# A change to a kernel

A Trainium2 kernel in raw Bass. Each change is traced through the code before it is run; then its result is given, and at the end why.

## The inputs

From the reference program:

~~~python
kernel_name = 'mk_prb_d1_jaxref_r8_17d8d5'
_drawn_inputs = setup_inputs
def setup_inputs(seed: int=0):
    np.random.seed(seed)
    _w = jnp.asarray
    def _L0_attn_setup():
        import jax, jax.numpy as jnp
        import numpy as np
        D_MODEL = 128
        NUM_HEADS = 16
        D_HEAD = 64
        N_CTX = 256
        BATCH = 4
        NEG_INF = -10000000000.0
        key = jax.random.key(seed)
        k1, k2, k3, k4, k5 = jax.random.split(key, 5)
        s = 1.0 / np.sqrt(D_MODEL).astype(np.float32)
        x = jax.random.normal(k1, (BATCH, N_CTX, D_MODEL), dtype=jnp.float32)
        W_K = jax.random.normal(k2, (NUM_HEADS, D_HEAD, D_MODEL), dtype=jnp.float32) * s
        W_Q = jax.random.normal(k3, (NUM_HEADS, D_HEAD, D_MODEL), dtype=jnp.float32) * s
        W_V = jax.random.normal(k4, (NUM_HEADS, D_HEAD, D_MODEL), dtype=jnp.float32) * s
        W_O = jax.random.normal(k5, (D_MODEL, NUM_HEADS * D_HEAD), dtype=jnp.float32) * s
        return {'x': x, 'W_K': W_K, 'W_Q': W_Q, 'W_V': W_V, 'W_O': W_O}
    _L0_attn_in = _L0_attn_setup()
    def _L0_ffn_setup():
        import jax, jax.numpy as jnp
        import numpy as np
        NUM_EXPERTS_TOTAL = 9
        TOP_K = 2
        key = jax.random.key(seed)
        k0, k1, k2, k3, k4 = jax.random.split(key, 5)
        B, S, H, I = (2, 256, 128, 352)
        E = NUM_EXPERTS_TOTAL
        x = jax.random.normal(k0, (B, S, H), dtype=jnp.float32)
        Wr = jax.random.normal(k1, (H, E), dtype=jnp.float32) * 0.02
        Wg = jax.random.normal(k2, (E, H, I), dtype=jnp.float32) * 0.02
        Wu = jax.random.normal(k3, (E, H, I), dtype=jnp.float32) * 0.02
        Wd = jax.random.normal(k4, (E, I, H), dtype=jnp.float32) * 0.02
        return {'x': x, 'Wr': Wr, 'Wg': Wg, 'Wu': Wu, 'Wd': Wd}
    _L0_ffn_in = _L0_ffn_setup()
    _d = {'L0_attn_x': _L0_attn_in['x'], 'L0_attn_W_K': _L0_attn_in['W_K'], 'L0_attn_W_Q': _L0_attn_in['W_Q'], 'L0_attn_W_V': _L0_attn_in['W_V'], 'L0_attn_W_O': _L0_attn_in['W_O'], 'L0_ffn_Wr': _L0_ffn_in['Wr'], 'L0_ffn_Wg': _L0_ffn_in['Wg'], 'L0_ffn_Wu': _L0_ffn_in['Wu'], 'L0_ffn_Wd': _L0_ffn_in['Wd']}
    _x0 = _d['L0_attn_x']
    _d['L0_attn_x'] = jax.random.normal(jax.random.fold_in(jax.random.key(seed), 1), (2, 1024, 128), dtype=_x0.dtype)
    del _x0
    return _d
def setup_inputs(seed=0):
    import zlib
    import numpy as np
    out = dict(_drawn_inputs(seed))
    spreads = {}
    factors = {'L0_ffn_Wr': 8.0, 'L0_ffn_Wg': 8.0, 'L0_ffn_Wu': 8.0, 'L0_ffn_Wd': 8.0}
    for name, (base, spread) in spreads.items():
        noise = np.random.default_rng([zlib.crc32(name.encode()), seed]).standard_normal(out[name].shape)
        drawn = base * np.exp(spread * noise) if base else spread * noise
        out[name] = jnp.asarray(drawn.astype(out[name].dtype))
    for name, factor in factors.items():
        out[name] = (out[name] * factor).astype(out[name].dtype)
    return out
~~~

## The kernel

This version passes the check below. Parts that the changes do not touch are left out, as marked.

~~~python
from contextlib import ExitStack
import concourse.bass as bass
from concourse import mybir
ALU = mybir.AluOpType
ACT = mybir.ActivationFunctionType
AX_X = mybir.AxisListType.X
F32 = mybir.dt.float32
F32R = mybir.dt.float32r
BF16 = mybir.dt.bfloat16
P = 128
EPS = 1e-5
MASKED = -1e30
# ... lines 13 to 24 left out
):
    BATCH, S, D = x.shape
    HEADS, DH, _ = W_K.shape
    E, _, I = Wg.shape
    T = BATCH * S
    TT = T // P
    QT = S // P
    BLK = 512
    TB = T // BLK
    TPB = BLK // P
    QB = S // BLK
    PAIRS = HEADS // 2
    MT = -(-I // P)
    IP = MT * P
    ILAST = I - (MT - 1) * P
# ... lines 40 to 44 left out
    def wait(eng, sem, value):
        if not isinstance(value, int) or value > 0:
            eng.wait_ge(sem, value)
    with ExitStack() as ctx:
        def sb(name, shape, dt=F32, stack=None):
            return (stack or ctx).enter_context(nc.sbuf_tensor(name, shape, dt))
# ... lines 51 to 54 left out
        ps_big = psum("ps_big", [P, 2, 2 * BLK])
        ps_mid = psum("ps_mid", [P, 2, BLK])
        ps_z = psum("ps_z", [P, BLK])
        ps_misc = psum("ps_misc", [P, BLK])
        x_tok = sb("x_tok", [P, TT, D])
        xT_hi = sb("xT_hi", [P, T], F32R)
        xT_lo = sb("xT_lo", [P, T], F32R)
        acc = sb("acc", [P, T])
        ident = sb("ident", [P, P])
        ident_bf = sb("ident_bf", [P, P], BF16)
        causal_bf = sb("causal_bf", [P, P], BF16)
# ... lines 66 to 71 stand in the diff
        std = sb("std", [P, TT], stack=moe)
        rstd = sb("rstd", [P, TT], stack=moe)
        xn = sb("xn", [P, TT, D], stack=moe)
        xT = sb("xT", [P, T], stack=moe)
        wr_sb = sb("wr_sb", [P, E], stack=moe)
        rank = sb("rank", [P, TT, E], stack=moe)
        logit = sb("logit", [P, TT, E], stack=moe)
        prob = sb("prob", [P, TT, E], stack=moe)
        left = sb("left", [P, TT, E], stack=moe)
        pick = sb("pick", [P, 2, TT, E], stack=moe)
        vote = sb("vote", [P, TT, E], stack=moe)
        top = sb("top", [P, 4, TT], stack=moe)
        cw = sb("cw", [P, TT, E], stack=moe)
        cwT = sb("cwT", [E, T], stack=moe)
        raw_g = [sb(f"raw_g{j}", [P, I], stack=moe) for j in range(3)]
        raw_u = [sb(f"raw_u{j}", [P, I], stack=moe) for j in range(3)]
        raw_d = [sb(f"raw_d{j}", [P, MT, D], stack=moe) for j in range(3)]
        g_hi = [sb(f"g_hi{j}", [P, IP], F32R, moe) for j in range(3)]
        g_lo = [sb(f"g_lo{j}", [P, IP], F32R, moe) for j in range(3)]
        u_hi = [sb(f"u_hi{j}", [P, IP], F32R, moe) for j in range(3)]
        u_lo = [sb(f"u_lo{j}", [P, IP], F32R, moe) for j in range(3)]
        d_hi = [sb(f"d_hi{j}", [P, MT, D], F32R, moe) for j in range(3)]
        d_lo = [sb(f"d_lo{j}", [P, MT, D], F32R, moe) for j in range(3)]
        cw_bc = [sb(f"cw_bc{j}", [P, T], stack=moe) for j in range(3)]
        silu = [sb(f"silu{j}", [P, BLK], stack=moe) for j in range(2)]
        hid = [sb(f"hid{j}", [P, BLK], stack=moe) for j in range(2)]
        hid_hi = [sb(f"hid_hi{j}", [P, BLK], F32R, moe) for j in range(2)]
# ... lines 99 to 114 stand in the diff
        z_low = sb("z_low", [P, BLK])
        z_sum = [sb(f"z_sum{j}", [P, BLK]) for j in range(QB)]
        z_hi = [sb(f"z_hi{j}", [P, BLK], F32R) for j in range(QB)]
        z_lo = [sb(f"z_lo{j}", [P, BLK], F32R) for j in range(QB)]
        neg_max = sb("neg_max", [P, 4 * QT])
        den = sb("den", [P, 4 * QT])
        rden = sb("rden", [P, 4 * QT])
        x_in = sem("x_in"); wr_in = sem("wr_in"); qkv_in = sem("qkv_in"); o_in = sem("o_in")
        raw_in = [sem(f"raw_in{j}") for j in range(3)]
# ... lines 124 to 127 left out
        xT_ready = sem("xT_ready"); xT_copied = sem("xT_copied"); xhi_done = sem("xhi_done"); xlo_done = sem("xlo_done")
        logit_ready = sem("logit_ready"); shifted = sem("shifted"); exped = sem("exped")
        cw_done = sem("cw_done"); cwT_ready = sem("cwT_ready"); cwT_copied = sem("cwT_copied")
        whi_done = sem("whi_done"); wlo_done = sem("wlo_done")
        gate_ready = sem("gate_ready"); up_ready = sem("up_ready"); silu_done = sem("silu_done")
        hid_done = sem("hid_done"); hidhi_done = sem("hidhi_done"); hidlo_done = sem("hidlo_done")
        down_done = sem("down_done"); y_scaled = sem("y_scaled"); y_added = sem("y_added")
        pads_zero = sem("pads_zero")
        proj_filled = sem("proj_filled"); proj_copied = sem("proj_copied"); proj_split = sem("proj_split")
        stacked = sem("stacked")
        s_ready = sem("s_ready"); max_done = sem("max_done"); exp_done = sem("exp_done")
        rden_done = sem("rden_done"); normed = sem("normed")
        t_ready = sem("t_ready"); pT_copied = sem("pT_copied"); pT_split = sem("pT_split")
        z_ready = sem("z_ready"); z_moved = sem("z_moved"); z_summed = sem("z_summed")
# ... lines 142 to 148 stand in the diff
        BPI = 3 * TB
        ITER = E // 3
        YBUF = 2
        DOWN_LAG = 2
        UPH = 2 * QT
        AHEAD = 3
        GROUPS = [t // TPB + 1 for t in range(QT)]
        GPH = sum(GROUPS)
# ... lines 157 to 162 stand in the diff
        OUT_SLOT = [UPH, UPH + 5]
        SPLIT = [n for n in PROJ if n[0] != "v"]
        assert max(PROJ_SLOT.values()) < UPH <= min(OUT_SLOT)
        STACKS = 8
        def proj_count(p, k):
            return len(PROJ_FIRST) + len(PROJ) * p + k + 1
        def split_count(p, k):
            return 7 + len(SPLIT) * p + sum(n[0] != "v" for n in PROJ[:k + 1])
        def slot_plan(first, last):
            plan = {s: [] for s in range(-1, 3 * UPH)}
            for b in (-1, 0, 1):
                events = [(PROJ_SLOT[PROJ[k]], ("proj", k)) for k in range(9 * b, 9 * b + 9) if b >= 0 and not (last and b == 1)]
                for j in range(QB):
                    for h in range(2):
                        for at, k0, k1 in PV_SLOTS[j]:
# ... lines 178 to 202 left out
        def _(sp):
            sp.dma_start(x_tok[:], x_tiles).then_inc(x_in, 16)
            sp.dma_start(wr_sb[:], Wr).then_inc(wr_in, 16)
            def load_expert(e, j):
                pick_e = (lambda w: w[e]) if isinstance(e, int) else (lambda w: w[bass.ds(e, 1)].rearrange("a r c -> (a r) c"))
                sp.dma_start(raw_g[j][:], pick_e(Wg)).then_inc(raw_in[j], 16)
                sp.dma_start(raw_u[j][:], pick_e(Wu)).then_inc(raw_in[j], 16)
                wd = pick_e(Wd)
                sp.dma_start(raw_d[j][:, 0:MT - 1, :], wd[0:(MT - 1) * P].rearrange("(m r) c -> r m c", r=P)).then_inc(raw_in[j], 16)
                sp.dma_start(raw_d[j][0:ILAST, MT - 1, :], wd[(MT - 1) * P:I]).then_inc(raw_in[j], 16)
# ... lines 213 to 215 left out
            def load_qkv(p):
                for m, w in enumerate(w_pairs):
                    src = w[p] if isinstance(p, int) else w[bass.ds(p, 1)].rearrange("a r d -> (a r) d")
                    sp.dma_start(raw_qkv[:, m, :], src).then_inc(qkv_in, 16)
            def load_o(p):
                src = W_O[:, p * P:(p + 1) * P] if isinstance(p, int) else W_O[:, bass.ds(p * P, P)]
                sp.dma_start(raw_o[:], src).then_inc(o_in, 16)
            def stack(p, b):
                k_q1, k_k1 = (1, 3) if b == 1 else (11, 13)
                before = p if b == 1 else p - 1
                wait(sp, proj_split, split_count(before, k_q1))
                for h in range(2):
                    rows = slice(DH * h, DH * (h + 1))
                    for part in range(2):
                        sp.dma_start(q_st[b][h][DH * part:DH * (part + 1), :].bitcast(F32),
                                     q_parts[rows, part, :].bitcast(F32)).then_inc(stacked, 16)
                wait(sp, proj_split, split_count(before, k_k1))
                for h in range(2):
                    rows = slice(DH * h, DH * (h + 1))
# ... lines 235 to 249 stand in the diff
                    sp.wait_ge(wlo_done, 3 * it + j + 1)
# ... lines 251 to 257 stand in the diff
                    load_qkv(p + 1)
                stack(p, 1)
                if not last:
                    wait(sp, proj_filled, proj_count(p, 8))
                    load_o(p + 1)
                    stack(p + 1, 0)
# ... lines 264 to 267 left out
            for g in range(TB):
                sp.wait_ge(out_made, g + 1)
                sp.dma_start(out_tiles[:, g * TPB:(g + 1) * TPB, :], x_tok[:, g * TPB:(g + 1) * TPB, :]).then_inc(out_sent, 16)
            sp.wait_ge(out_sent, 16 * TB)
        @block.gpsimd
        def _(pool):
            pool.memset(ident[:], 0.0).then_inc(pool_order, 1)
# ... lines 275 to 294 left out
            pool.memset(acc[:], 0.0).then_inc(y_added, YBUF)
            def split_expert(e, j):
                pool.wait_ge(whi_done, 4 * e + 4)
                pool.tensor_tensor(g_lo[j][:, 0:I], raw_g[j][:], g_hi[j][:, 0:I].bitcast(F32), ALU.subtract)
                pool.tensor_tensor(u_lo[j][:, 0:I], raw_u[j][:], u_hi[j][:, 0:I].bitcast(F32), ALU.subtract)
                pool.tensor_tensor(d_lo[j][:, 0:MT - 1, :], raw_d[j][:, 0:MT - 1, :], d_hi[j][:, 0:MT - 1, :].bitcast(F32), ALU.subtract)
                pool.tensor_tensor(d_lo[j][0:ILAST, MT - 1, :], raw_d[j][0:ILAST, MT - 1, :],
                                   d_hi[j][0:ILAST, MT - 1, :].bitcast(F32), ALU.subtract).then_inc(wlo_done, 1)
            split_expert(0, 0)
            def experts(it, last):
                for k in range(BPI):
                    pool.wait_ge(y_scaled, YBUF + BPI * it + k + 1)
                    blk = slice((k % TB) * BLK, (k % TB + 1) * BLK)
                    pool.tensor_tensor(acc[:, blk], acc[:, blk], y_sc[k % YBUF][:], ALU.add).then_inc(y_added, 1)
# ... lines 309 to 313 left out
            pool.wait_ge(y_added, YBUF + E * TB)
# ... lines 315 to 317 left out
            last.then_inc(pads_zero, 1)
            def norm(p, n):
# ... lines 320 to 323 left out
                pool.tensor_tensor(rows, rows, col.to_broadcast([P, width]), ALU.mult).then_inc(normed, 1)
            def split_z(p, b, j):
                pool.wait_ge(zhi_done, o_count(p, b, j))
                pool.tensor_tensor(z_lo[j][:], z_sum[j][:], z_hi[j][:].bitcast(F32), ALU.subtract).then_inc(zlo_done, 1)
# ... lines 328 to 333 left out
            def iteration(p, first, last):
                plan = slot_plan(first, last)
                for s in range(2 * UPH):
# ... lines 337 to 339 left out
                    elif not last:
# ... lines 341 to 343 left out
            with pool.Fori(1, PAIRS - 1) as p:
                iteration(p, False, False)
            iteration(PAIRS - 1, False, True)
            for s in range(2 * UPH - 1, 3 * UPH):
# ... lines 348 to 354 stand in the diff
                act.wait_ge(xT_ready, g + 1)
                blk = slice(g * BLK, (g + 1) * BLK)
                nc.scalar.activation(xT[:, blk], xT_bank[g], ACT.Copy).then_inc(xT_copied, 1)
# ... lines 358 to 370 stand in the diff
            def experts(it, last):
                for n in range(UPI + 1):
                    if n < UPI:
                        act.wait_ge(gate_ready, UPI * it + n + 1)
                        if n >= 2:
                            act.wait_ge(hid_done, UPI * it + n - 1)
                        nc.scalar.activation(silu[n % 2][:], ps_big[:, n % 2, 0:BLK], ACT.Silu).then_inc(silu_done, 1)
                    if n >= 1:
                        m = n - 1
                        act.wait_ge(hid_done, UPI * it + m + 1)
                        if m >= 2:
                            act.wait_ge(down_done, UPI * it + m - 1)
                        nc.scalar.activation(hid_hi[m % 2][:], hid[m % 2][:], ACT.Copy).then_inc(hidhi_done, 1)
# ... lines 384 to 389 left out
            def exp(p, n):
# ... lines 391 to 394 left out
                else:
                    wait(act, t_ready, group_count(p - 1, n - 4 + 2 * UPH))
                nc.scalar.activation(probs[n % 4][:, 0:width], ps_big[:, n % 2, off:off + width], ACT.Exp,
                                     bias=neg_max[:, n:n + 1], accum_out=den[:, n:n + 1]).then_inc(exp_done, 1)
            def copy_probs(p, n):
                head, i = divmod(n, QT)
                j = i // TPB
                if i % TPB == 0:
                    wait(act, z_ready, z_count(p, head // 2, head % 2, j) - 2)
                for g in range(GROUPS[i]):
                    count = group_count(p, n) - GROUPS[i] + g + 1
                    tiles = min(TPB, i + 1 - g * TPB)
                    bank = (head * GPH + sum(GROUPS[:i]) + g) % 2
                    act.wait_ge(t_ready, count)
# ... lines 409 to 436 stand in the diff
                nc.scalar.activation(z_low[DH * h:DH * (h + 1), :], ps_z[other, :], ACT.Copy).then_inc(z_moved, 1)
            def copy_z(p, b, j):
                act.wait_ge(z_summed, z_count(p, b, 1, j))
                wait(act, o_ready, o_count(p, b, j) - 2)
                nc.scalar.activation(z_hi[j][:], z_sum[j][:], ACT.Copy).then_inc(zhi_done, 1)
            def copy_others(p, events):
                for kind, arg in events:
                    if kind == "z":
                        b, h, j = arg
                        move_z(p if b >= 0 else p - 1, b % 2, h, j)
                    if kind == "zz":
                        b, j = arg
# ... lines 449 to 456 stand in the diff
                plan = slot_plan(first, last)
                for s in range(2 * UPH):
                    copy_others(p, plan[s - 1])
                    copy_probs(p, s)
# ... lines 461 to 463 left out
                    elif not last:
# ... lines 465 to 472 left out
        def _(dve):
            order = [0]
            def then(ins):
# ... lines 476 to 481 stand in the diff
            then(ins)
# ... lines 483 to 488 stand in the diff
                nc.vector.tensor_scalar(xn[:, t, :], x_tok[:, t, :], meanvar[:, t, 0:1], rstd[:, t:t + 1],
                                        ALU.subtract, ALU.mult).then_inc(xn_done, 1)
            for g in range(TB):
                dve.wait_ge(xhi_done, g + 1)
                blk = slice(g * BLK, (g + 1) * BLK)
                nc.vector.tensor_tensor(xT_lo[:, blk], xT_bank[g], xT_hi[:, blk].bitcast(F32), ALU.subtract).then_inc(xlo_done, 1)
            def spread(col):
                return col.unsqueeze(2).to_broadcast([P, TT, E])
            dve.wait_ge(logit_ready, 1)
            logits = ps_misc[:, 0:TT * E].rearrange("p (t e) -> p t e", e=E)
            then(nc.vector.reduce_max(top[:, 0, :], logits, AX_X))
            nc.vector.tensor_tensor(logit[:], logits, spread(top[:, 0, :]), ALU.subtract).then_inc(shifted, 1)
# ... lines 501 to 503 left out
            for c in range(2):
                then(nc.vector.reduce_max(top[:, c, :], now[:], AX_X))
                then(nc.vector.tensor_tensor(vote[:], now[:], spread(top[:, c, :]), ALU.is_equal))
                then(nc.vector.tensor_tensor(vote[:], vote[:], rank[:], ALU.mult))
                then(nc.vector.reduce_max(top[:, 2, :], vote[:], AX_X))
                then(nc.vector.tensor_tensor(pick[:, c], vote[:], spread(top[:, 2, :]), ALU.is_equal))
                if c == 0:
                    then(nc.vector.scalar_tensor_tensor(out=left[:], in0=pick[:, 0], scalar=-2.0, in1=prob[:],
                                                        op0=ALU.mult, op1=ALU.add))
                    now = left
            then(nc.vector.tensor_tensor(top[:, 3, :], top[:, 0, :], top[:, 1, :], ALU.add))
            then(nc.vector.reciprocal(top[:, 2, :], top[:, 3, :]))
            then(nc.vector.tensor_tensor(vote[:], pick[:, 0], pick[:, 1], ALU.add))
# ... lines 517 to 522 stand in the diff
                        dve.wait_ge(silu_done, UPI * it + n + 1)
                        dve.wait_ge(up_ready, UPI * it + n + 1)
                        if n >= 2:
                            dve.wait_ge(hidlo_done, UPI * it + n - 1)
                        nc.vector.tensor_tensor(hid[n % 2][:], ps_big[:, n % 2, BLK:2 * BLK], silu[n % 2][:], ALU.mult).then_inc(hid_done, 1)
                    if 1 <= n <= UPI:
                        m = n - 1
                        dve.wait_ge(hidhi_done, UPI * it + m + 1)
                        if m >= 2:
                            dve.wait_ge(down_done, UPI * it + m - 1)
                        nc.vector.tensor_tensor(hid_lo[m % 2][:], hid[m % 2][:], hid_hi[m % 2][:].bitcast(F32), ALU.subtract).then_inc(hidlo_done, 1)
                    if n >= 5 and (n - 5) % 3 == 0:
                        k = (n - 5) // 3
                        if k % TB == 0:
                            dve.wait_ge(cw_in[k // TB], 16 * it + 16)
                        dve.wait_ge(down_done, UPI * it + MT * (k + 1))
                        dve.wait_ge(y_added, BPI * it + k + 1)
                        blk = slice((k % TB) * BLK, (k % TB + 1) * BLK)
                        nc.vector.tensor_tensor(y_sc[k % YBUF][:], ps_mid[:, k % 2, :], cw_bc[k // TB][:, blk], ALU.mult).then_inc(y_scaled, 1)
            with dve.Fori(0, ITER) as it:
                experts(it)
            def row_max(p, n):
                off, width, _ = score_cols(n % QT)
# ... lines 546 to 551 left out
            def split_probs(p, n):
                head, i = divmod(n, QT)
                j = i // TPB
                for g in range(GROUPS[i]):
                    count = group_count(p, n) - GROUPS[i] + g + 1
                    tiles = min(TPB, i + 1 - g * TPB)
                    bank = (head * GPH + sum(GROUPS[:i]) + g) % 2
                    dve.wait_ge(pT_copied, count)
# ... lines 560 to 588 stand in the diff
                rows = slice(DH * h, DH * (h + 1))
                nc.vector.tensor_tensor(z_sum[j][rows, :], ps_z[rows, :], z_low[rows, :], ALU.add).then_inc(z_summed, 1)
            def add_o(p, b, j):
                dve.wait_ge(o_ready, o_count(p, b, j))
                blk = slice(b * S + j * BLK, b * S + (j + 1) * BLK)
                nc.vector.tensor_tensor(acc[:, blk], ps_misc[:, :], acc[:, blk], ALU.add).then_inc(o_added, 1)
            def split_others(p, events):
                for kind, arg in events:
                    if kind == "z":
                        b, h, j = arg
                        sum_z(p if b >= 0 else p - 1, b % 2, h, j)
                    if kind == "proj":
                        split_proj(p, arg, 1 - arg // 9)
# ... lines 602 to 609 stand in the diff
            recip(0, 0)
            def iteration(p, first, last):
                plan = slot_plan(first, last)
                for s in range(2 * UPH):
# ... lines 614 to 616 left out
                    elif not last:
# ... lines 618 to 621 left out
                    elif not last:
# ... lines 623 to 631 left out
            for g in range(TB):
                dve.wait_ge(acc_turned, g + 1)
                tiles = slice(g * TPB, (g + 1) * TPB)
                nc.vector.tensor_tensor(x_tok[:, tiles, :], xT_bank[g].rearrange("p (t d) -> p t d", t=TPB),
                                        x_tok[:, tiles, :], ALU.add).then_inc(out_made, 1)
        @block.tensor
        def _(pe):
            def product(dst, w, m, start=True, stop=True):
# ... lines 640 to 646 stand in the diff
                if t % TPB == TPB - 1:
                    ins.then_inc(xT_ready, 1)
            pe.wait_ge(wr_in, 16)
            for t in range(TT):
# ... lines 651 to 663 stand in the diff
                        j, tb, mt = n // UPE, n % UPE // MT, n % MT
                        if n % UPE == 0:
                            pe.wait_ge(wlo_done, 3 * it + j + 1)
                        if n >= 2:
                            pe.wait_ge(hid_done, UPI * it + n - 1)
                        cols, blk = slice(mt * P, (mt + 1) * P), slice(tb * BLK, (tb + 1) * BLK)
                        xs = (xT_hi[:, blk], xT_lo[:, blk])
                        product(ps_big[:, n % 2, 0:BLK], (g_hi[j][:, cols], g_lo[j][:, cols]), xs).then_inc(gate_ready, 1)
                        product(ps_big[:, n % 2, BLK:2 * BLK], (u_hi[j][:, cols], u_lo[j][:, cols]), xs).then_inc(up_ready, 1)
                    if n >= DOWN_LAG:
                        m = n - DOWN_LAG
                        j, k, mt = m // UPE, m // MT, m % MT
                        pe.wait_ge(hidlo_done, UPI * it + m + 1)
                        if mt == 0:
                            pe.wait_ge(y_scaled, BPI * it + k + 1)
                        ins = product(ps_mid[:, k % 2, :], (d_hi[j][:, mt, :], d_lo[j][:, mt, :]),
                                      (hid_hi[m % 2][:], hid_lo[m % 2][:]), start=mt == 0, stop=mt == MT - 1)
# ... lines 681 to 687 stand in the diff
                    pe.wait_ge(stacked, 16 * STACKS * (2 * p + half + 1))
                wait(pe, exp_done, unit_count(p, n) - 2)
                off, width, parts = score_cols(i)
                diag = off + width - P
                w = q_st[half][h][:, i * P:(i + 1) * P]
                for c0, c1 in parts:
# ... lines 694 to 697 left out
                    for part in range(2):
                        ins = nc.tensor.matmul(ps_big[:, n % 2, c0:c1], w, k_st[half][h][:, part, c0 - off:c1 - off],
                                               start=part == 0 and not masked, stop=part == 1, skip_group_check=True)
                ins.then_inc(s_ready, 1)
            def turn_probs(p, n):
                head, i = divmod(n, QT)
                pe.wait_ge(normed, unit_count(p, n))
                for g in range(GROUPS[i]):
                    count = group_count(p, n) - GROUPS[i] + g + 1
                    bank = (head * GPH + sum(GROUPS[:i]) + g) % 2
                    wait(pe, pT_split, count - 2)
                    for c in range(min(TPB, i + 1 - g * TPB)):
                        kt = g * TPB + c
                        ins = nc.tensor.transpose(ps_mid[:, bank, c * P:(c + 1) * P], probs[n % 4][:, kt * P:(kt + 1) * P], ident[:])
                    ins.then_inc(t_ready, 1)
            def probs_v(p, b, h, j, k0, k1):
                if k0 == 0:
                    pe.wait_ge(pT_split, group_count(p, b * UPH + h * QT + TPB * (j + 1) - 1))
                    wait(pe, z_summed, z_count(p, b, h, j) - 1)
                if k0 == 0 and h == 0 and j == 0:
                    k = 17 if b == 0 else 7
                    pe.wait_ge(proj_split, split_count(p if b else p - 1, k))
                tiles = TPB * (j + 1)
                for kt in range(k0, k1):
                    c0 = min(max(kt - TPB * j, 0), TPB - 2) * P
                    w = v_st[b][:, kt, h, :, :].rearrange("p a c -> p (a c)")
                    nc.tensor.matmul(ps_z[:, c0:BLK], w, pT_hi[j][:, kt, c0:BLK], start=kt == 0, stop=False, skip_group_check=True)
                    ins = nc.tensor.matmul(ps_z[:, c0:BLK], w, pT_lo[j][:, kt, c0:BLK], start=False, stop=kt == tiles - 1, skip_group_check=True)
                if k1 == tiles:
                    ins.then_inc(z_ready, 1)
            last_misc = []
            def misc_free():
                if last_misc:
                    s, value = last_misc.pop()
                    wait(pe, s, value)
            def project(p, k, half_next):
                name = PROJ[k]
# ... lines 735 to 761 stand in the diff
                    pe.wait_ge(proj_split, split_count(p, 8))
                product(ps_misc[:, :], (wo_hi[:], wo_lo[:]), (z_hi[j][:], z_lo[j][:])).then_inc(o_ready, 1)
                last_misc.append((o_added, o_count(p, b, j)))
            def others(p, events):
                for kind, arg in events:
                    if kind == "pv":
                        b, *rest = arg
                        probs_v(p if b >= 0 else p - 1, b % 2, *rest)
                    if kind == "proj":
                        project(p, arg, 1 - arg // 9)
# ... lines 772 to 782 stand in the diff
                for s in range(2 * UPH):
                    turn_probs(p, s)
                    n = s + AHEAD
                    if n < 2 * UPH:
                        scores(p, n)
                    elif not last:
# ... lines 789 to 797 left out
            for t in range(TT):
                ins = nc.tensor.transpose(xT_bank[t // TPB][:, (t % TPB) * P:(t % TPB + 1) * P], acc[:, t * P:(t + 1) * P], ident[:])
                if t % TPB == TPB - 1:
                    ins.then_inc(acc_turned, 1)
# ... lines 802 to 804 left out
def kernel(**inputs):
# ... lines 806 to 811 left out
    for name in _INS:
        a = _np.ascontiguousarray(inputs[name])
        arrays[f"in_{name}_dram"] = a
        args.append(nc.dram_tensor(f"in_{name}_dram", a.shape, _mybir.dt.from_np(a.dtype), kind="ExternalInput").ap())
    for i, (shape, dtype) in enumerate(_OUTS):
        dt = _mybir.dt.from_np(_np.dtype(dtype))
        args.append(nc.dram_tensor(f"out_{i}_dram", shape, dt, kind="ExternalOutput").ap())
# ... lines 819 to 822 left out
~~~

## The check

Each version is built for the chip and then run in the instruction-level simulator with its race detector on. The run must end, and the outputs must be finite and agree with the reference within bounds. A version can fail by a data race, a semaphore race, a deadlock, NaN or inf, wrong values, a read of memory that it has not written, or a refusal by the build. The simulator fills memory that was never written with NaN and refuses most reads of bytes that still belong to an earlier tile.

## Change 1, to the kernel above

~~~diff
--- before.py
+++ after.py
@@ -66,6 +66,18 @@
         eps_col = sb("eps_col", [P, 1])
         raw_qkv = sb("raw_qkv", [P, 3, D])
         raw_o = sb("raw_o", [P, P])
+        def q_stack(b):
+            return [sb(f"q_st{b}{h}", [P, S], F32R) for h in range(2)]
+        def k_stack(b):
+            return [sb(f"k_st{b}{h}", [P, 2, S], F32R) for h in range(2)]
+        def v_stack(b):
+            return sb(f"v_st{b}", [P, QT, 2, 2, DH], F32R)
+        w_hi = sb("w_hi", [P, 3, P], F32R)
+        w_lo = sb("w_lo", [P, 3, P], F32R)
+        q_parts = sb("q_parts", [P, 2, S], F32R)
+        k_parts = sb("k_parts", [P, 2, S], F32R)
+        vT = sb("vT", [P, S])
+        q_st, k_st, v_st = [q_stack(0)], [k_stack(0)], [v_stack(0)]
         moe = ExitStack()
         stats = sb("stats", [P, TT, 6], stack=moe)
         meanvar = sb("meanvar", [P, TT, 2], stack=moe)
@@ -99,16 +111,11 @@
         hid_lo = [sb(f"hid_lo{j}", [P, BLK], F32R, moe) for j in range(2)]
         y_sc = [sb(f"y_sc{j}", [P, BLK], stack=moe) for j in range(2)]
         moe.close()
-        w_hi = sb("w_hi", [P, 3, P], F32R)
-        w_lo = sb("w_lo", [P, 3, P], F32R)
         wo_hi = sb("wo_hi", [P, D], F32R)
         wo_lo = sb("wo_lo", [P, D], F32R)
-        q_parts = sb("q_parts", [P, 2, S], F32R)
-        k_parts = sb("k_parts", [P, 2, S], F32R)
-        vT = sb("vT", [P, S])
-        q_st = [[sb(f"q_st{b}{h}", [P, S], F32R) for h in range(2)] for b in range(2)]
-        k_st = [[sb(f"k_st{b}{h}", [P, 2, S], F32R) for h in range(2)] for b in range(2)]
-        v_st = [sb(f"v_st{b}", [P, QT, 2, 2, DH], F32R) for b in range(2)]
+        q_st.append(q_stack(1))
+        k_st.append(k_stack(1))
+        v_st.append(v_stack(1))
         probs = [sb(f"probs{j}", [P, S]) for j in range(4)]
         pT_hi = [sb(f"pT_hi{j}", [P, TPB * (j + 1), BLK], F32R) for j in range(QB)]
         pT_lo = [sb(f"pT_lo{j}", [P, TPB * (j + 1), BLK], F32R) for j in range(QB)]
@@ -142,7 +149,7 @@
         zhi_done = sem("zhi_done"); zlo_done = sem("zlo_done")
         o_ready = sem("o_ready"); o_added = sem("o_added")
         acc_turned = sem("acc_turned"); out_made = sem("out_made")
-        cwT_bank = [ps_mid[:, 0, :], ps_mid[:, 1, :], ps_z[:, :], ps_misc[:, :]]
+        cwT_bank = [ps_mid[:, 1, :], ps_misc[:, :]] * 2
         xT_bank = [ps_big[:, g // 2, (g % 2) * BLK:(g % 2 + 1) * BLK] for g in range(TB)]
         UPE = TB * MT
         UPI = 3 * UPE
@@ -157,6 +164,8 @@
         PROJ = ["q0", "q1", "k0", "k1", "v0", "v1", "t0", "t1", "wo",
                 "wqkv", "q0", "q1", "k0", "k1", "v0", "v1", "t0", "t1"]
         PROJ_FIRST = PROJ[9:]
+        FIRST_BANK = {"wqkv": ps_z[:, :], "q0": xT_bank[0], "q1": xT_bank[1], "k0": xT_bank[2], "k1": xT_bank[3],
+                      "v0": ps_z[:, :], "v1": ps_mid[:, 0, :], "t0": ps_z[:, :], "t1": ps_mid[:, 0, :]}
         PROJ_SLOT = {"wqkv": 1, "q0": 2, "q1": 3, "k0": 5, "k1": 6, "v0": 7, "v1": 9, "t0": 10, "t1": 11, "wo": 12}
         PV_SLOTS = [[(5, 0, 4)], [(8, 0, 3), (9, 3, 6), (10, 6, 8)]]
         SUM_SLOT = [UPH - 2, UPH + 3]
@@ -235,15 +244,16 @@
                     for copy in range(2):
                         sp.dma_start(k_st[b][h][DH * copy:DH * (copy + 1), :, :].bitcast(F32),
                                      k_parts[rows, :, :].bitcast(F32)).then_inc(stacked, 16)
+            load_qkv(0)
             for e in range(3):
                 load_expert(e, e)
-            load_qkv(0)
             load_o(0)
             sp.wait_ge(cwT_copied, TB)
             sp.dma_start(cw_dram, cwT[:]).then_inc(cw_out, 16)
             sp.wait_ge(cw_out, 16)
             for e in range(3):
                 load_cw(e, e)
+            stack(0, 0)
             with sp.Fori(0, ITER - 1) as it:
                 for j in range(3):
                     nxt = sp.snap(3 * it + j + 3)
@@ -251,7 +261,6 @@
                     load_expert(nxt, j)
                     sp.wait_ge(y_scaled, YBUF + 12 * it + 4 * (j + 1))
                     load_cw(nxt, j)
-            stack(0, 0)
             def iteration(p, last):
                 if not last:
                     wait(sp, proj_filled, proj_count(p - 1, 9))
@@ -348,7 +357,37 @@
                 split_others(PAIRS - 1, slot_plan(False, True)[s])
         @block.scalar
         def _(act):
+            def split_expert(e, j, count):
+                act.wait_ge(raw_in[j], 64 * count)
+                nc.scalar.activation(g_hi[j][:, 0:I], raw_g[j][:], ACT.Copy).then_inc(whi_done, 1)
+                nc.scalar.activation(u_hi[j][:, 0:I], raw_u[j][:], ACT.Copy).then_inc(whi_done, 1)
+                nc.scalar.activation(d_hi[j][:, 0:MT - 1, :], raw_d[j][:, 0:MT - 1, :], ACT.Copy).then_inc(whi_done, 1)
+                nc.scalar.activation(d_hi[j][0:ILAST, MT - 1, :], raw_d[j][0:ILAST, MT - 1, :], ACT.Copy).then_inc(whi_done, 1)
+            def copy_proj(p, k, half, b_next, bank=ps_misc[:, :]):
+                name = PROJ[k]
+                act.wait_ge(proj_filled, proj_count(p, k))
+                if name == "wqkv":
+                    nc.scalar.activation(w_hi[:, 0, :], bank[:, 0:P], ACT.Copy, scale=DH ** -0.5)
+                    ins = nc.scalar.activation(w_hi[:, 1:3, :], bank[:, P:3 * P].rearrange("p (m r) -> p m r", m=2), ACT.Copy)
+                elif name == "wo":
+                    ins = nc.scalar.activation(wo_hi[:], bank[:, 0:P], ACT.Copy)
+                elif name[0] in "qk":
+                    c = int(name[1])
+                    if name == "q0":
+                        wait(act, stacked, 16 * STACKS * half)
+                    dst = q_parts if name[0] == "q" else k_parts
+                    ins = nc.scalar.activation(dst[:, 0, c * BLK:(c + 1) * BLK], bank, ACT.Copy)
+                elif name[0] == "v":
+                    c = int(name[1])
+                    ins = nc.scalar.activation(vT[:, c * BLK:(c + 1) * BLK], bank, ACT.Copy)
+                else:
+                    c = int(name[1])
+                    ins = nc.scalar.activation(v_st[b_next][:, c * TPB:(c + 1) * TPB, :, 0, :],
+                                               bank.rearrange("p (t h c) -> p t h c", t=TPB, h=2), ACT.Copy)
+                ins.then_inc(proj_copied, 1)
             act.wait_ge(const_made, 6)
+            split_expert(0, 0, 1)
+            copy_proj(-1, 9, 0, 0, FIRST_BANK["wqkv"])
             act.wait_ge(var_done, 1)
             nc.scalar.activation(std[:], meanvar[:, :, 1], ACT.Sqrt, bias=eps_col[:]).then_inc(std_done, 1)
             for g in range(TB):
@@ -358,13 +397,8 @@
                 nc.scalar.activation(xT_hi[:, blk], xT_bank[g], ACT.Copy).then_inc(xhi_done, 1)
             act.wait_ge(shifted, 1)
             nc.scalar.activation(prob[:], logit[:], ACT.Exp).then_inc(exped, 1)
-            def split_expert(e, j, count):
-                act.wait_ge(raw_in[j], 64 * count)
-                nc.scalar.activation(g_hi[j][:, 0:I], raw_g[j][:], ACT.Copy).then_inc(whi_done, 1)
-                nc.scalar.activation(u_hi[j][:, 0:I], raw_u[j][:], ACT.Copy).then_inc(whi_done, 1)
-                nc.scalar.activation(d_hi[j][:, 0:MT - 1, :], raw_d[j][:, 0:MT - 1, :], ACT.Copy).then_inc(whi_done, 1)
-                nc.scalar.activation(d_hi[j][0:ILAST, MT - 1, :], raw_d[j][0:ILAST, MT - 1, :], ACT.Copy).then_inc(whi_done, 1)
-            split_expert(0, 0, 1)
+            for k in range(1, 9):
+                copy_proj(-1, 9 + k, 0, 0, FIRST_BANK[PROJ_FIRST[k]])
             for g in range(TB):
                 act.wait_ge(cwT_ready, g + 1)
                 nc.scalar.activation(cwT[:, g * BLK:(g + 1) * BLK], cwT_bank[g][0:E, :], ACT.Copy).then_inc(cwT_copied, 1)
@@ -409,28 +443,6 @@
                     nc.scalar.activation(pT_hi[j][:, g * TPB:g * TPB + tiles, (i % TPB) * P:(i % TPB + 1) * P],
                                          ps_mid[:, bank, 0:tiles * P].rearrange("p (t q) -> p t q", t=tiles),
                                          ACT.Copy).then_inc(pT_copied, 1)
-            def copy_proj(p, k, half, b_next):
-                name = PROJ[k]
-                act.wait_ge(proj_filled, proj_count(p, k))
-                if name == "wqkv":
-                    nc.scalar.activation(w_hi[:, 0, :], ps_misc[:, 0:P], ACT.Copy, scale=DH ** -0.5)
-                    ins = nc.scalar.activation(w_hi[:, 1:3, :], ps_misc[:, P:3 * P].rearrange("p (m r) -> p m r", m=2), ACT.Copy)
-                elif name == "wo":
-                    ins = nc.scalar.activation(wo_hi[:], ps_misc[:, 0:P], ACT.Copy)
-                elif name[0] in "qk":
-                    c = int(name[1])
-                    if name == "q0":
-                        wait(act, stacked, 16 * STACKS * half)
-                    dst = q_parts if name[0] == "q" else k_parts
-                    ins = nc.scalar.activation(dst[:, 0, c * BLK:(c + 1) * BLK], ps_misc[:, :], ACT.Copy)
-                elif name[0] == "v":
-                    c = int(name[1])
-                    ins = nc.scalar.activation(vT[:, c * BLK:(c + 1) * BLK], ps_misc[:, :], ACT.Copy)
-                else:
-                    c = int(name[1])
-                    ins = nc.scalar.activation(v_st[b_next][:, c * TPB:(c + 1) * TPB, :, 0, :],
-                                               ps_misc[:, :].rearrange("p (t h c) -> p t h c", t=TPB, h=2), ACT.Copy)
-                ins.then_inc(proj_copied, 1)
             def move_z(p, b, h, j):
                 act.wait_ge(z_ready, z_count(p, b, h, j))
                 other = slice(DH * (1 - h), DH * (2 - h))
@@ -449,8 +461,7 @@
                         copy_z(p if b >= 0 else p - 1, b % 2, j)
                     if kind == "proj":
                         copy_proj(p, arg, 2 * p + 1 + arg // 9, 1 - arg // 9)
-            for k in range(9):
-                copy_proj(-1, 9 + k, 0, 0)
+            act.wait_ge(y_added, YBUF + E * TB)
             for n in range(AHEAD - 1):
                 exp(0, n)
             def iteration(p, first, last):
@@ -476,6 +487,29 @@
                 order[0] += 1
                 ins.then_inc(dve_order, 1)
                 dve.wait_ge(dve_order, order[0])
+            def split_proj(p, k, b_next, bank=ps_misc[:, :]):
+                name = PROJ[k]
+                if name[0] == "v":
+                    return
+                dve.wait_ge(proj_copied, proj_count(p, k))
+                if name == "wqkv":
+                    nc.vector.scalar_tensor_tensor(out=w_lo[:, 0, :], in0=bank[:, 0:P], scalar=DH ** -0.5,
+                                                   in1=w_hi[:, 0, :].bitcast(F32), op0=ALU.mult, op1=ALU.subtract)
+                    ins = nc.vector.tensor_tensor(w_lo[:, 1:3, :], bank[:, P:3 * P].rearrange("p (m r) -> p m r", m=2),
+                                                  w_hi[:, 1:3, :].bitcast(F32), ALU.subtract)
+                elif name == "wo":
+                    ins = nc.vector.tensor_tensor(wo_lo[:], bank[:, 0:P], wo_hi[:].bitcast(F32), ALU.subtract)
+                elif name[0] in "qk":
+                    c = int(name[1])
+                    t = q_parts if name[0] == "q" else k_parts
+                    blk = slice(c * BLK, (c + 1) * BLK)
+                    ins = nc.vector.tensor_tensor(t[:, 1, blk], bank, t[:, 0, blk].bitcast(F32), ALU.subtract)
+                else:
+                    c = int(name[1])
+                    tiles = slice(c * TPB, (c + 1) * TPB)
+                    ins = nc.vector.tensor_tensor(v_st[b_next][:, tiles, :, 1, :], bank.rearrange("p (t h c) -> p t h c", t=TPB, h=2),
+                                                  v_st[b_next][:, tiles, :, 0, :].bitcast(F32), ALU.subtract)
+                ins.then_inc(proj_split, 1)
             dve.wait_ge(x_in, 16)
             for t in range(TT):
                 ins = nc.vector.bn_stats(stats[:, t, :], x_tok[:, t, :])
@@ -483,6 +517,7 @@
             for t in range(TT):
                 ins = nc.vector.bn_aggr(meanvar[:, t, :], stats[:, t, :])
             ins.then_inc(var_done, 1)
+            split_proj(-1, 9, 0, FIRST_BANK["wqkv"])
             dve.wait_ge(std_done, 1)
             then(nc.vector.reciprocal(rstd[:], std[:]))
             for t in range(TT):
@@ -517,6 +552,8 @@
             then(nc.vector.tensor_tensor(left[:], vote[:], prob[:], ALU.mult))
             nc.vector.tensor_tensor(cw[:], left[:], spread(top[:, 2, :]), ALU.mult).then_inc(cw_done, 1)
             nc.vector.memset(y_sc[0][:], 0.0).then_inc(y_scaled, YBUF)
+            for k in range(1, 9):
+                split_proj(-1, 9 + k, 0, FIRST_BANK[PROJ_FIRST[k]])
             def experts(it):
                 for n in range(UPI + 3):
                     if n < UPI:
@@ -560,29 +597,6 @@
                     kt, q = slice(g * TPB, g * TPB + tiles), slice((i % TPB) * P, (i % TPB + 1) * P)
                     nc.vector.tensor_tensor(pT_lo[j][:, kt, q], ps_mid[:, bank, 0:tiles * P].rearrange("p (t q) -> p t q", t=tiles),
                                             pT_hi[j][:, kt, q].bitcast(F32), ALU.subtract).then_inc(pT_split, 1)
-            def split_proj(p, k, b_next):
-                name = PROJ[k]
-                if name[0] == "v":
-                    return
-                dve.wait_ge(proj_copied, proj_count(p, k))
-                if name == "wqkv":
-                    nc.vector.scalar_tensor_tensor(out=w_lo[:, 0, :], in0=ps_misc[:, 0:P], scalar=DH ** -0.5,
-                                                   in1=w_hi[:, 0, :].bitcast(F32), op0=ALU.mult, op1=ALU.subtract)
-                    ins = nc.vector.tensor_tensor(w_lo[:, 1:3, :], ps_misc[:, P:3 * P].rearrange("p (m r) -> p m r", m=2),
-                                                  w_hi[:, 1:3, :].bitcast(F32), ALU.subtract)
-                elif name == "wo":
-                    ins = nc.vector.tensor_tensor(wo_lo[:], ps_misc[:, 0:P], wo_hi[:].bitcast(F32), ALU.subtract)
-                elif name[0] in "qk":
-                    c = int(name[1])
-                    t = q_parts if name[0] == "q" else k_parts
-                    blk = slice(c * BLK, (c + 1) * BLK)
-                    ins = nc.vector.tensor_tensor(t[:, 1, blk], ps_misc[:, :], t[:, 0, blk].bitcast(F32), ALU.subtract)
-                else:
-                    c = int(name[1])
-                    tiles = slice(c * TPB, (c + 1) * TPB)
-                    ins = nc.vector.tensor_tensor(v_st[b_next][:, tiles, :, 1, :], ps_misc[:, :].rearrange("p (t h c) -> p t h c", t=TPB, h=2),
-                                                  v_st[b_next][:, tiles, :, 0, :].bitcast(F32), ALU.subtract)
-                ins.then_inc(proj_split, 1)
             def sum_z(p, b, h, j):
                 dve.wait_ge(z_moved, z_count(p, b, h, j))
                 wait(dve, zlo_done, o_count(p, b, j) - 2)
@@ -602,8 +616,6 @@
                     if kind == "o":
                         b, j = arg
                         add_o(p if b >= 0 else p - 1, b % 2, j)
-            for k in range(9):
-                split_proj(-1, 9 + k, 0)
             dve.wait_ge(y_added, YBUF + E * TB)
             for n in range(AHEAD - 1):
                 row_max(0, n)
@@ -640,7 +652,24 @@
                 nc.tensor.matmul(dst, w[0], m[0], start=start, stop=False, skip_group_check=True)
                 nc.tensor.matmul(dst, w[1], m[0], start=False, stop=False, skip_group_check=True)
                 return nc.tensor.matmul(dst, w[0], m[1], start=False, stop=stop, skip_group_check=True)
+            def fill_proj(name, half_next, bank=ps_misc[:, :]):
+                if name == "wqkv":
+                    for m in range(3):
+                        ins = nc.tensor.transpose(bank[:, m * P:(m + 1) * P], raw_qkv[:, m, :], ident[:])
+                elif name == "wo":
+                    ins = nc.tensor.transpose(bank[:, 0:P], raw_o[:], ident[:])
+                elif name[0] in "qkv":
+                    m, c = "qkv".index(name[0]), int(name[1])
+                    blk = slice(half_next * S + c * BLK, half_next * S + (c + 1) * BLK)
+                    ins = product(bank, (w_hi[:, m, :], w_lo[:, m, :]), (xT_hi[:, blk], xT_lo[:, blk]))
+                else:
+                    for t in range(TPB):
+                        kt = int(name[1]) * TPB + t
+                        ins = nc.tensor.transpose(bank[:, t * P:(t + 1) * P], vT[:, kt * P:(kt + 1) * P], ident[:])
+                ins.then_inc(proj_filled, 1)
             pe.wait_ge(const_made, 6)
+            pe.wait_ge(qkv_in, 48)
+            fill_proj("wqkv", 0, FIRST_BANK["wqkv"])
             for t in range(TT):
                 pe.wait_ge(xn_done, t + 1)
                 ins = nc.tensor.transpose(xT_bank[t // TPB][:, (t % TPB) * P:(t % TPB + 1) * P], xn[:, t, :], ident[:])
@@ -651,13 +680,21 @@
                 pe.wait_ge(xT_copied, t // TPB + 1)
                 ins = nc.tensor.matmul(ps_misc[:, t * E:(t + 1) * E], xT[:, t * P:(t + 1) * P], wr_sb[:], start=True, stop=True)
             ins.then_inc(logit_ready, 1)
+            pe.wait_ge(proj_split, 1)
+            pe.wait_ge(xlo_done, TB)
+            for name in PROJ_FIRST[1:]:
+                if name == "t0":
+                    pe.wait_ge(proj_copied, 7)
+                fill_proj(name, 0, FIRST_BANK[name])
             pe.wait_ge(cw_done, 1)
             for t in range(TT):
+                if t % TPB == 0:
+                    wait(pe, cwT_copied, t // TPB - 1)
                 ins = nc.tensor.transpose(cwT_bank[t // TPB][0:E, (t % TPB) * P:(t % TPB + 1) * P], cw[:, t, :], ident[:])
                 if t % TPB == TPB - 1:
                     ins.then_inc(cwT_ready, 1)
             pe.wait_ge(cwT_copied, TB)
-            pe.wait_ge(xlo_done, TB)
+            pe.wait_ge(proj_split, 7)
             def experts(it):
                 for n in range(UPI + DOWN_LAG):
                     if n < UPI:
@@ -681,7 +718,7 @@
                         ins.then_inc(down_done, 1)
             with pe.Fori(0, ITER) as it:
                 experts(it)
-            pe.wait_ge(y_added, YBUF + E * TB)
+            pe.wait_ge(hid_done, UPI * ITER)
             def scores(p, n):
                 half, h, i = n // UPH, n // QT % 2, n % QT
                 if n % UPH == 0:
@@ -735,27 +772,15 @@
                 misc_free()
                 if name == "wqkv":
                     pe.wait_ge(qkv_in, 48 * (p + 2))
-                    for m in range(3):
-                        ins = nc.tensor.transpose(ps_misc[:, m * P:(m + 1) * P], raw_qkv[:, m, :], ident[:])
                 elif name == "wo":
                     pe.wait_ge(o_in, 16 * (p + 1))
-                    ins = nc.tensor.transpose(ps_misc[:, 0:P], raw_o[:], ident[:])
-                elif name[0] in "qkv":
-                    m, c = "qkv".index(name[0]), int(name[1])
-                    if name == "q0" and half_next == 0:
-                        pe.wait_ge(proj_split, split_count(p, 9))
-                    blk = slice(half_next * S + c * BLK, half_next * S + (c + 1) * BLK)
-                    ins = product(ps_misc[:, :], (w_hi[:, m, :], w_lo[:, m, :]), (xT_hi[:, blk], xT_lo[:, blk]))
-                else:
-                    c = int(name[1])
-                    if c == 0:
-                        pe.wait_ge(proj_copied, proj_count(p, k - 1))
-                    for t in range(TPB):
-                        kt = c * TPB + t
-                        ins = nc.tensor.transpose(ps_misc[:, t * P:(t + 1) * P], vT[:, kt * P:(kt + 1) * P], ident[:])
-                ins.then_inc(proj_filled, 1)
+                elif name == "q0" and half_next == 0:
+                    pe.wait_ge(proj_split, split_count(p, 9))
+                elif name == "t0":
+                    pe.wait_ge(proj_copied, proj_count(p, k - 1))
+                fill_proj(name, half_next)
                 last_misc.append((proj_copied, proj_count(p, k)) if name[0] == "v" else (proj_split, split_count(p, k)))
-            def output(p, b, j, previous=False):
+            def output(p, b, j):
                 misc_free()
                 pe.wait_ge(zlo_done, o_count(p, b, j))
                 if b == 0 and j == 0:
@@ -772,11 +797,9 @@
                     if kind == "o":
                         b, j = arg
                         output(p if b >= 0 else p - 1, b % 2, j)
-            for k in range(9):
-                project(-1, 9 + k, 0)
-            pe.wait_ge(pads_zero, 1)
             for n in range(AHEAD):
                 scores(0, n)
+            pe.wait_ge(pads_zero, 1)
             def iteration(p, first, last):
                 plan = slot_plan(first, last)
                 last_misc[:] = [(proj_split, split_count(p - 1, 17))]
~~~

### Trace

1. Hunks in order.
- The allocation hunk moves w_hi, w_lo, q_parts, k_parts, vT and the b=0 q_st/k_st/v_st ahead of the `moe` stack. The b=1 stacks are appended after `moe.close()`.
- cwT_bank becomes ps_mid[1] and ps_misc, each used twice. FIRST_BANK gives the first nine projections ps_z, the four ps_big banks and ps_mid[0].
- SP: `load_qkv(0)` comes earlier, and `stack(0, 0)` moves before the expert loop.
- ACT: split_expert(0) and wqkv move to the front, eight copies follow the Exp, and a y_added wait precedes `exp`.
- DVE: wqkv is split after bn_aggr, and eight splits follow the y_sc memset.
- PE: fill_proj is factored out and runs early. The wait before `scores` becomes hid_done, and the pads_zero wait moves below the first scores.

2. Space. S=1024, T=2048, TT=16, E=9, I=352, MT=3. Before the moved tiles: x_tok, xT_hi, xT_lo and acc take 32768 B; ident, ident_bf and causal_bf 1024; eps_col, raw_qkv and raw_o 2052. That is 35844.
The moved tiles are w 3072, q_parts and k_parts 16384, vT 4096, q_st 8192, k_st 16384, v_st 8192, in all 56320. The base is 92164.
The moe tiles: 640 for stats to rstd, 16384 for xn and xT, 36 for wr, 3456+1152+256 for the router, 8192 for cwT, 13056 raw, 27648 for the weight halves, 24576 for cw_bc, 20480 for the block buffers. That is 115876, so the peak is 208040.
The Trainium skill gives 224 KiB less 16 KiB of scratch, about 208 KiB. The margin is about 4,800 B, and padding of a few small tiles (4 B, 36 B) does not use it up. The attention phase adds up to about 206212, the same tiles as before.

3. What still shares bytes? From offset 92164 wo_hi, wo_lo, q_st[1], k_st[1], v_st[1], probs, pT, the z tiles and neg_max/den/rden overlie moe tiles. The early work writes only w, q_parts, k_parts, vT and the b=0 stacks, all below 92164. wo and the b=1 stacks are first written in iteration 0, by engines past y_added or by DMAs waiting on their splits. The aliasing is clear of the early work.

4. Counts. proj_count(-1,9)=9-18+10=1, and k=17 gives 9. SPLIT has 14 names; split_count(-1,17)=7-14+14=7. For `stack(0, 0)`, split_count(-1,11)=7-14+10=3 (wqkv, q0, q1) and k=13 gives 5. These equal the increments of the nine early projections, of which v0 and v1 do not increment proj_split.

5. wqkv. PE waits const_made 6 for ident and `qkv_in, 48` (three DMAs of 16), then transposes into ps_z. ACT waits proj_filled 1 and DVE waits proj_copied 1, so the ACT and DVE reads of ps_z are ordered.
Can this cycle? ACT needs raw_in[0]=64, which SP issues without any wait. DVE increments var_done before it waits for ACT's copy, and ACT waits var_done after that copy. No cycle.

6. q0 to k1. PE waits `proj_split, 1` and `xlo_done, TB`. Split 1 covers w_hi and w_lo. xlo_done 4 covers xT_lo and the last DVE read of every xT_bank; each DVE read waited xhi_done, which follows both ACT reads of that bank. Overwriting the four ps_big banks is therefore ordered. Each is then read by ACT (proj_filled) and by DVE (proj_copied), in separate banks from PE's next product.

7. v and t. v0 writes ps_z; its last reader, wqkv's split, was covered by proj_split 1. v1 takes ps_mid[0], which is unused before that. For t0, `pe.wait_ge(proj_copied, 7)`: wqkv, q0, q1, k0, k1, v0, v1 are exactly seven, so vT is complete and ACT has left ps_z and ps_mid[0]. t0 and t1 then reuse these two.
ACT reaches copies 2 to 7 needing only `shifted`, which DVE raises from the logits that PE has already issued. PE's stall at t0 resolves.

8. cwT on two banks. At t=0 and t=4 the values are -1 and 0, which `wait` skips. At t=8 it waits 1, at t=12 it waits 2: the copy of the group that used the same bank. ps_misc held the logits; DVE has read them before cw_done. ps_mid[1] is fresh, and splits of t1 read ps_mid[0], another bank. ACT copies cwT after all nine projections, which PE filled earlier, so no cycle appears here either.

9. Before the experts: `cwT_copied, TB` and `proj_split, 7`. Gate and up products overwrite ps_big, down products ps_mid. Split 7 is the last DVE read of these banks, and each DVE split follows the ACT copy. The xlo_done wait was moved earlier, not lost.

10. SP. `stack(0, 0)` stands after the cw loads; it needs splits 3 and 5, which DVE makes before its expert loop, so the loop's loads are only delayed. Eight DMAs give stacked 128. load_qkv(1) overwrites raw_qkv after proj_filled 1, when the three transposes have completed.
Could later stack DMAs meet the 128 wait? stack(0,1) needs split 9, which follows PE's project in iteration 0, hence after PE's own scores wait, and follows ACT's `wait(act, stacked, 128)` for half 1. The same ACT wait protects q_parts from being overwritten.

11. PE no longer waits y_added. `hid_done, 108` = 36·3 is the last DVE read of ps_big, and DVE waited silu_done, so ACT's read has ended too. scores(0,0..2) reads q_st[0] and k_st[0] after stacked 128, neither aliased with moe. n=2 waits for an exp; the helper is left out, but two exps are issued ahead by ACT independent of pads_zero.
ACT's exp writes probs over raw and weight tiles; the new `act.wait_ge(y_added, YBUF + E * TB)` = 38 precedes it. y_added implies y_scaled, hence down_done and the last reads of hid and d. DVE has the same wait before row_max writes neg_max over y_sc.

12. Does PE touch ps_mid too early? turn_probs waits `normed`, from the pool engine after its own y_added 38, by when DVE's y_scaled reads of ps_mid have ended. pads_zero is still awaited before any probs_v reads pT.

13. project lost its bodies but keeps misc_free, the qkv_in and o_in waits, the q0 wait on split_count(p,9) and the t0 wait. Its first ps_misc use follows cwT_copied 4. The operands of fill_proj, copy_proj and split_proj are the old ones with another PSUM bank, at most 512 columns; each DVE instruction has one PSUM input, which the Trainium skill allows. FIRST_BANK is built after xT_bank, and v_st[1] exists before any block runs.

14. Weighed up: no fault was found. The riskiest new access is scores writing ps_big before the expert tail drains, closed by `pe.wait_ge(hid_done, UPI * ITER)`. The next is the tight SBUF total, which fits by about 4,800 B. The forecast is a pass.

Verdict before the run: it passes the check (chance of passing: 88 in 100).

### Result

The version passed the check.

## Why change 1 passed

A near version failed with a data race:

~~~text
RaceCondition: Single-core race (core 0)
WRITE(d_hi0) without proper synchronization with prior op WRITE(d_hi0) which is Pool instruction #27, but this WRITE is only synchronized with Pool instructions through #4.
Prior Instruction I-308 :  PL Memset out=[dt.float32@d_hi0_set+256:[[384, 128], [1, 128]]] mode=Const constant=0 
Current Instruction I-772 : ACT Activation out=[dt.float32r@d_hi0_set+256:[[384, 96], [1, 128]]] in=[dt.float32@raw_d0_set+256:[[384, 96], [1, 128]], 0, 1, 0] func=ActivationFunctionType.Copy  update:S[whi_done]++1
~~~

From that version to this one:

~~~diff
--- before.py
+++ after.py
@@ -386,7 +386,7 @@
                                                bank.rearrange("p (t h c) -> p t h c", t=TPB, h=2), ACT.Copy)
                 ins.then_inc(proj_copied, 1)
+            act.wait_ge(const_made, 6)
             split_expert(0, 0, 1)
             copy_proj(-1, 9, 0, 0, FIRST_BANK["wqkv"])
-            act.wait_ge(const_made, 6)
             act.wait_ge(var_done, 1)
             nc.scalar.activation(std[:], meanvar[:, :, 1], ACT.Sqrt, bias=eps_col[:]).then_inc(std_done, 1)
~~~

The move of `split_expert(0, 0, 1)` to the head of the ACT queue was the easiest place to break the version. The call writes `d_hi[j][0:ILAST, MT - 1, :]` for j = 0, and Pool also zeroes that last tile: the message shows Memset I-308 on d_hi0 at +256, 128 columns over 128 partitions. ACT's copy I-772 covers the same columns on 96 partitions.

If ACT could run before the memset, zeros could replace the weights. `act.wait_ge(raw_in[j], 64 * count)` orders ACT only after the DMAs, not after Pool.

The line that holds is `act.wait_ge(const_made, 6)`, which here stands before the call. The near version has the same line after `copy_proj(-1, 9, 0, 0, FIRST_BANK["wqkv"])`. There the message finds ACT synchronized with Pool only through #4, while the memset is #27. Moving that one line clears it, so the wait covers the memset. Where Pool issues the memset and increments const_made is left out. The rule, two writers of the same bytes on two engines need a wait between them, is the message's and agrees with the Trainium skill on independent engines.

Before the change the call stood far below that wait, which protected it.

On a chip. No chip run of this version is shown, and a pass in the simulator leaves that open.

The trace in hindsight. The forecast was right, but the riskiest spot was not closed. Step 5 takes const_made only for PE's `ident` and, ahead of ACT's `split_expert`, names only raw_in; Pool's memset of d_hi0 and `act.wait_ge(const_made, 6)` ahead of `split_expert(0, 0, 1)` go unnamed. Step 14 calls the early scores the riskiest access; the near run failed elsewhere. Step 1 miscounts slightly: of the eight DVE `split_proj` calls after the y_sc memset, those for v0 and v1 return at once, so six splits follow, as the counts of step 4 already assume. 

Recounted and confirmed: 208040 B with about 4,800 B left, 206212 B later, split counts 3, 5 and 9, hid_done 108, y_added 38. The pass settles the space doubt of step 2 and the cwT bank reuse of step 8 for this build and simulator. Step 11 leaned on a left-out helper, and step 12 on left-out Pool lines.

To carry over. When a write is moved earlier on its engine, look for every other engine that initialises the same tile, such as a memset of padding, and check that the wait covering that initialisation still stands above the moved write.
